# A change to a kernel

A Trainium2 kernel in Tile for eight cores. Each change is traced through the code before it is run; then its result is given, and at the end why.

## The inputs

From the reference program:

~~~python
kernel_name = 'mk_seq_postln_d1_jaxref_r4_ab91af'
_drawn_inputs = setup_float32
def setup_float32(seed: int=0):
    np.random.seed(seed)
    _w = jnp.asarray
    def _L0_attn_setup():
        import jax, jax.numpy as jnp
        import numpy as np
        H, HKV, HD = (16, 4, 128)
        def _rope(x, cos, sin):
            xr = x.reshape(*x.shape[:-1], HD // 2, 2)
            a, b = (xr[..., 0], xr[..., 1])
            c = cos[None, :, None, :]
            s = sin[None, :, None, :]
            return jnp.stack([a * c - b * s, a * s + b * c], axis=-1).reshape(x.shape)
        key = jax.random.key(0)
        ks = jax.random.split(key, 5)
        B, T, C = (2, 512, 512)
        std = 0.02
        return {'x': jax.random.normal(ks[0], (B, T, C), jnp.float32), 'Wq': jax.random.normal(ks[1], (C, H * HD), jnp.float32) * std, 'bq': jnp.zeros((H * HD,), jnp.float32), 'Wk': jax.random.normal(ks[2], (C, HKV * HD), jnp.float32) * std, 'bk': jnp.zeros((HKV * HD,), jnp.float32), 'Wv': jax.random.normal(ks[3], (C, HKV * HD), jnp.float32) * std, 'bv': jnp.zeros((HKV * HD,), jnp.float32), 'Wo': jax.random.normal(ks[4], (H * HD, C), jnp.float32) * std, 'bo': jnp.zeros((C,), jnp.float32)}
    _L0_attn_in = _L0_attn_setup()
    def _L0_ffn_setup():
        import jax, jax.numpy as jnp
        import numpy as np
        TOP_K = 8
        CAPACITY = 256
        key = jax.random.key(0)
        k1, k2, k3, k4 = jax.random.split(key, 4)
        B, S, H, E, I = (2, 256, 512, 64, 192)
        hidden_states = jax.random.normal(k1, (B, S, H), dtype=jnp.float32)
        router_weight = jax.random.normal(k2, (E, H), dtype=jnp.float32) * 0.02
        gate_up_proj = jax.random.normal(k3, (E, H, 2 * I), dtype=jnp.float32) * 0.02
        down_proj = jax.random.normal(k4, (E, I, H), dtype=jnp.float32) * 0.02
        return {'hidden_states': hidden_states, 'router_weight': router_weight, 'gate_up_proj': gate_up_proj, 'down_proj': down_proj}
    _L0_ffn_in = _L0_ffn_setup()
    _d = {'L0_attn_x': _L0_attn_in['x'], 'L0_attn_Wq': _L0_attn_in['Wq'], 'L0_attn_bq': _L0_attn_in['bq'], 'L0_attn_Wk': _L0_attn_in['Wk'], 'L0_attn_bk': _L0_attn_in['bk'], 'L0_attn_Wv': _L0_attn_in['Wv'], 'L0_attn_bv': _L0_attn_in['bv'], 'L0_attn_Wo': _L0_attn_in['Wo'], 'L0_attn_bo': _L0_attn_in['bo'], 'L0_ffn_router_weight': _L0_ffn_in['router_weight'], 'L0_ffn_gate_up_proj': _L0_ffn_in['gate_up_proj'], 'L0_ffn_down_proj': _L0_ffn_in['down_proj']}
    _x0 = _d['L0_attn_x']
    _d['L0_attn_x'] = jax.random.normal(jax.random.fold_in(jax.random.key(0), 1), (1, 2048, 512), dtype=_x0.dtype)
    del _x0
    return _d
def setup_float32(seed=0):
    import zlib
    import numpy as np
    out = dict(_drawn_inputs(seed))
    spreads = {'L0_attn_bq': (0.0, 0.8),
     'L0_attn_bk': (0.0, 0.8),
     'L0_attn_bv': (0.0, 0.1),
     'L0_attn_bo': (0.0, 0.1)}
    factors = {'L0_attn_Wq': 3.572,
     'L0_attn_Wk': 3.514,
     'L0_ffn_router_weight': 5.471,
     'L0_ffn_gate_up_proj': 4.936,
     'L0_ffn_down_proj': 4.934}
    for name, (base, spread) in spreads.items():
        noise = np.random.default_rng([zlib.crc32(name.encode()), seed]).standard_normal(out[name].shape)
        drawn = base * np.exp(spread * noise) if base else spread * noise
        out[name] = jnp.asarray(drawn.astype(out[name].dtype))
    for name, factor in factors.items():
        out[name] = (out[name] * factor).astype(out[name].dtype)
    return out
def setup_inputs():
    return {k: jnp.asarray(v).astype(jnp.bfloat16) for k, v in setup_float32(0).items()}
~~~

## The kernel

This version passes the check below.

~~~python
import contextlib
import ml_dtypes
import numpy as np
import concourse.bass as bass
from concourse import mybir
BF = mybir.dt.bfloat16
F32 = mybir.dt.float32
I32 = mybir.dt.int32
U32 = mybir.dt.uint32
FR = mybir.dt.float32r
KM = 64.0
A = mybir.ActivationFunctionType
O = mybir.AluOpType
X = mybir.AxisListType.X
G8 = [list(range(8))]
T, C, NB = 2048, 512, 16
def input_shard_spec():
    return {
        "L0_attn_Wk": (None, ("core_a", "core_b")),
        "L0_attn_bk": (("core_a", "core_b"),),
        "L0_attn_Wv": (None, ("core_a", "core_b")),
        "L0_attn_bv": (("core_a", "core_b"),),
        "L0_attn_Wq": (None, "hbm"),
        "L0_attn_bq": ("hbm",),
        "L0_ffn_gate_up_proj": (("core_a", "core_b", "hbm"), None, None),
        "L0_ffn_down_proj": (("core_a", "core_b", "hbm"), None, None),
    }
CONST = {}
def _consts():
    bf = ml_dtypes.bfloat16
    p = np.arange(128)
    cols = {}
    cols["ident"] = np.eye(128)
    cols["ustrict"] = (p[:, None] < p[None, :]).astype(float)
    cols["ones"] = np.ones((128, 128))
    cols["iota1"] = np.tile(np.arange(16.0)[None], (128, 1))
    cols["iota2"] = np.tile(np.arange(16.0)[None] + 1, (128, 1))
    cols["diag"] = (p[:, None] // 16 == np.arange(8)[None]).astype(float)
    cols["delta"] = (p[:, None] % 16 == np.arange(16)[None]).astype(float)
    b = np.arange(16)
    cols["bidx"] = np.tile(np.repeat(b, 1)[None].astype(float), (128, 1))
    off, out = {}, []
    pos = 0
    for k, v in cols.items():
        off[k] = (pos, v.shape[1])
        out.append(v)
        pos += v.shape[1]
    packed = np.concatenate(out, 1).astype(bf)
    pf = np.zeros((128, 2), np.float32)
    pf[:, 0] = p
    pf[:, 1] = 2048 + p
    d = np.arange(128)
    theta = (1.0 / 10000.0 ** (np.arange(0, 128, 2, dtype=np.float32) / np.float32(128))).astype(np.float32)
    fr = (np.arange(T, dtype=np.float32)[:, None] * theta[None, :]).astype(np.float32)
    cos = np.cos(fr.astype(np.float64)).T[d // 2]
    sin = np.sin(fr.astype(np.float64)).T[d // 2] * np.where(d % 2 == 0, -1.0, 1.0)[:, None]
    tab = np.stack([cos, sin], 1).astype(np.float32)
    tab = tab.reshape(128, 2, 4, 512).transpose(2, 0, 1, 3)
    return off, packed, pf, tab
def kernel(tc, ins, outs):
    nc = tc.nc
    off, packed, pf, tab = _consts()
    c_packed = nc.inline_tensor(packed, name="c_packed")
    c_pf = nc.inline_tensor(pf, name="c_pf")
    c_tab = nc.inline_tensor(np.ascontiguousarray(tab.reshape(4 * 128, 1024)), name="c_tab")
    c_idf = nc.inline_tensor(np.eye(128, dtype=np.float32), name="c_idf")
    x_d = ins["L0_attn_x"][0]
    out_d = outs[0][0]
    pid = nc.partition_id()
    x1_d = nc.dram_tensor("x1_d", [T, C], BF)
    y_d = nc.dram_tensor("y_d", [T + 128, C], BF)
    o_d = nc.dram_tensor("o_d", [T, C], BF)
    with tc.sbuf_pool(name="cst", bufs=1) as cst, tc.sbuf_pool(name="wk", bufs=2) as wk:
        def T1(shape, dt, name, tag=None):
            return cst.tile(shape, dt, name=name, tag=tag or name)
        x_sb = T1([128, NB, C], BF, "x_sb", tag="big0")
        xv = x_d.rearrange("(b p) c -> p b c", p=128)
        cp = T1([128, packed.shape[1]], BF, "cp")
        nc.scalar.dma_start(out=cp[:], in_=c_packed[:, :])
        tab_sb = T1([128, 4, 2, 512], F32, "tab_sb", tag="big1")
        for i in range(4):
            nc.sync.dma_start(out=x_sb[:, 4 * i:4 * i + 4, :], in_=xv[:, 4 * i:4 * i + 4, :])
            nc.sync.dma_start(out=tab_sb[:, i], in_=c_tab[128 * i:128 * i + 128, :].rearrange("p (s t) -> p s t", s=2))
        def cc(k):
            return cp[:, off[k][0]:off[k][0] + off[k][1]]
        ident = cc("ident")
        j = pid // 2
        wq = T1([128, 4, 2, 128], BF, "wq")
        wqv = ins["L0_attn_Wq"].rearrange("(a p) n -> p a n", p=128)
        wk_sb = T1([128, 4, 128], BF, "wk_sb")
        wv_sb = T1([128, 4, 128], BF, "wv_sb")
        nc.scalar.dma_start(out=wk_sb[:], in_=ins["L0_attn_Wk"].rearrange("(a p) n -> p a n", p=128))
        for i in range(2):
            nc.scalar.dma_start(out=wq[:, :, i, :], in_=wqv[:, :, bass.ds(j * 128 + 512 * i, 128)])
        nc.scalar.dma_start(out=wv_sb[:], in_=ins["L0_attn_Wv"].rearrange("(a p) n -> p a n", p=128))
        bqk = T1([128, 3], BF, "bqk")
        with nc.allow_non_contiguous_dma(reason="bias columns"):
            for i in range(2):
                nc.scalar.dma_start(out=bqk[:, i:i + 1], in_=ins["L0_attn_bq"][bass.ds(j * 128 + 512 * i, 128)].rearrange("(p o) -> p o", o=1))
            nc.scalar.dma_start(out=bqk[:, 2:3], in_=ins["L0_attn_bk"][:].rearrange("(p o) -> p o", o=1))
        bqkf = T1([128, 3], F32, "bqkf")
        nc.vector.tensor_copy(bqkf[:, 0:2], bqk[:, 0:2])
        nc.vector.tensor_scalar(bqkf[:, 2:3], bqk[:, 2:3], KM, None, op0=O.mult)
        bv = T1([128, 128], BF, "bv")
        nc.scalar.dma_start(out=bv[:], in_=ins["L0_attn_bv"][:].rearrange("(o n) -> o n", o=1).to_broadcast([128, 128]))
        idf = T1([128, 128], F32, "idf")
        nc.sync.dma_start(out=idf[:], in_=c_idf[:, :])
        bo = T1([128, C], BF, "bo")
        nc.sync.dma_start(out=bo[:], in_=ins["L0_attn_bo"][:].rearrange("(o n) -> o n", o=1).to_broadcast([128, C]))
        pfs = T1([128, 2], F32, "pfs")
        nc.sync.dma_start(out=pfs[:], in_=c_pf[:, :])
        rw = T1([64, C], BF, "rw")
        nc.sync.dma_start(out=rw[:], in_=ins["L0_ffn_router_weight"][:, :])
        xo = T1([128, 2, C], BF, "xo")
        for c in range(2):
            nc.sync.dma_start(out=xo[:, c, :], in_=x_d[bass.ds(pid * 128 + 1024 * c, 128), :])
        zt = T1([128, C], BF, "zt")
        nc.gpsimd.memset(zt[:], 0.0)
        zd = y_d[:, :].rearrange("(a p) c -> p a c", p=128)
        for a in range(17):
            nc.gpsimd.dma_start(out=zd[:, a, :], in_=zt[:])
        es = contextlib.ExitStack()
        at = es.enter_context(tc.sbuf_pool(name="at", bufs=2))
        wo = T1([128, 16, C], FR, "wo")
        wov = ins["L0_attn_Wo"].rearrange("(h p) n -> p h n", p=128)
        for h in range(0, 16, 4):
            wob = at.tile([128, 4, C], BF, name="wob", tag="p", bufs=3)
            nc.sync.dma_start(out=wob[:], in_=wov[:, h:h + 4, :])
            nc.gpsimd.tensor_copy(wo[:, h:h + 4, :], wob[:])
        xT = T1([128, 4, T], BF, "xT", tag="big2")
        kk = T1([128, 2, T], FR, "kk")
        vr = T1([128, NB, 130], FR, "vr")
        vl = T1([128, NB, 128], FR, "vl")
        ones32 = T1([128, 2 * NB], F32, "ones32")
        nc.vector.memset(ones32[:], 1.0)
        nc.vector.tensor_copy(vr[:, :, 128:130], ones32[:].rearrange("p (b o) -> p b o", o=2))
        osend = [None, None]
        wrT = T1([128, 4, 64], FR, "wrT")
        xb = T1([128, 2, C], F32, "xb")
        x1 = T1([128, 2, C], F32, "x1")
        x1b = T1([128, 2, C], BF, "x1b")
        msend = T1([128, 2, 8, 2, 8], BF, "msend")
        mrecv = T1([128, 2, 8, 16], BF, "mrecv")
        mhalf = T1([128, 1], F32, "mhalf")
        nc.vector.memset(mhalf[:], -0.5)
        SWAP = [i ^ 1 for i in range(32)]
        with tc.psum_pool(name="psS", bufs=2) as psS, tc.psum_pool(name="psV", bufs=2) as psV, tc.psum_pool(name="psM", bufs=2) as psM:
            def transpose_x(g):
                ps = psM.tile([128, 4, 256], BF, name="mi")
                for bb in range(2):
                    for a in range(4):
                        nc.tensor.transpose(ps[:, a, bb * 128:bb * 128 + 128], x_sb[:, 2 * g + bb, a * 128:a * 128 + 128], ident)
                if g % 2 == 0:
                    nc.vector.tensor_copy(xT[:, :, g * 256:g * 256 + 256], ps[:])
                else:
                    nc.scalar.copy(xT[:, :, g * 256:g * 256 + 256], ps[:])
            def proj(n, s):
                ps = psM.tile([128, 512], F32, name="mi")
                for a in range(4):
                    w = wq[:, a, s, :] if s < 2 else wk_sb[:, a, :]
                    nc.tensor.matmul(ps[:], lhsT=w, rhs=xT[:, a, n * 512:n * 512 + 512], start=(a == 0), stop=(a == 3))
                raw = at.tile([128, 512], F32, name="raw")
                nc.scalar.activation(raw[:], ps[:], A.Identity, bias=bqkf[:, s:s + 1], scale=1.0 if s < 2 else KM)
                sw = at.tile([128, 512], F32, name="sw")
                nc.vector.stream_shuffle(sw[:].bitcast(U32), raw[:].bitcast(U32), SWAP)
                nc.gpsimd.tensor_tensor(out=raw[:], in0=raw[:], in1=tab_sb[:, n, 0], op=O.mult)
                nc.vector.tensor_tensor(out=sw[:], in0=sw[:], in1=tab_sb[:, n, 1], op=O.mult)
                nc.vector.tensor_tensor(out=raw[:], in0=raw[:], in1=sw[:], op=O.add)
                if s < 2:
                    aa = at.tile([128, 2, 512], FR, name="aa", bufs=3)
                    nc.scalar.activation(aa[:, 0], raw[:], A.Copy, scale=1.0 - 1.0 / KM)
                    nc.vector.tensor_tensor(out=aa[:, 1], in0=raw[:], in1=aa[:, 0], op=O.subtract)
                    return aa
                b1 = kk[:, 0, n * 512:n * 512 + 512]
                nc.scalar.activation(b1, raw[:], A.Copy, scale=1.0 / KM)
                nc.vector.scalar_tensor_tensor(kk[:, 1, n * 512:n * 512 + 512], b1, -(KM - 1.0), raw[:], op0=O.mult, op1=O.add)
            def projv(n):
                ps = psM.tile([128, 4, 128], F32, name="mi")
                for t in range(4):
                    for a in range(4):
                        nc.tensor.matmul(ps[:, t, :], lhsT=xT[:, a, n * 512 + t * 128:n * 512 + t * 128 + 128], rhs=wv_sb[:, a, :], start=(a == 0), stop=(a == 3))
                vf = at.tile([128, 4, 128], F32, name="vf", tag="raw")
                nc.vector.tensor_tensor(out=vf[:], in0=ps[:], in1=bv[:].unsqueeze(1).to_broadcast([128, 4, 128]), op=O.add)
                nc.gpsimd.tensor_copy(vr[:, 4 * n:4 * n + 4, 0:128], vf[:])
                nc.gpsimd.tensor_tensor(out=vl[:, 4 * n:4 * n + 4, :], in0=vf[:], in1=vr[:, 4 * n:4 * n + 4, 0:128], op=O.subtract)
            def attn(n, i, aa):
                if osend[n // 2] is None:
                    osend[n // 2] = T1([128, 8, 2, 128], F32, f"osend{n // 2}", tag="osend")
                os = osend[n // 2]
                pv = [psV.tile([128, 2, 130], F32, name="pv") for _ in range(2)]
                started = [False, False]
                groups = [(2 * g, 2 * g + 1) for g in range(2 * n + 2)]
                def scores(g):
                    s = psS.tile([128, 2, 512], F32, name="s")
                    p = at.tile([128, 2, 512], FR, name="p", bufs=3)
                    for jj, kc in enumerate(groups[g]):
                        lo = max(0, kc - 4 * n) * 128
                        for u in range(2):
                            nc.tensor.matmul(s[:, jj, lo:512], lhsT=kk[:, u, kc * 128:kc * 128 + 128], rhs=aa[:, u, lo:512], start=(u == 0), stop=(u == 1))
                    if groups[g][0] < 4 * n:
                        nc.scalar.activation(p[:], s[:], A.Exp, scale=0.25)
                    else:
                        for jj, kc in enumerate(groups[g]):
                            lo = (kc - 4 * n) * 128
                            nc.scalar.activation(p[:, jj, lo:512], s[:, jj, lo:512], A.Exp, scale=0.25)
                            nc.gpsimd.affine_select(out=p[:, jj, lo:lo + 128], in_=p[:, jj, lo:lo + 128], pattern=[[1, 128]], compare_op=O.is_ge, fill=0.0, base=0, channel_multiplier=-1)
                    return p
                def pvmm(g, p):
                    for jj, kc in enumerate(groups[g]):
                        for t in range(max(0, kc - 4 * n), 4):
                            pp = p[:, jj, t * 128:t * 128 + 128]
                            nc.tensor.matmul(pv[t // 2][:, t % 2, :], lhsT=pp, rhs=vr[:, kc, :], start=not started[t // 2], stop=False, skip_group_check=True)
                            started[t // 2] = True
                            nc.tensor.matmul(pv[t // 2][:, t % 2, 0:128], lhsT=pp, rhs=vl[:, kc, :], start=False, stop=(kc == 4 * n + t), skip_group_check=True)
                prev = scores(0)
                for g in range(1, len(groups)):
                    cur = scores(g)
                    pvmm(g - 1, prev)
                    prev = cur
                pvmm(len(groups) - 1, prev)
                for h in range(2):
                    rec = wk.tile([128, 2, 1], F32, name="rec", bufs=4)
                    nc.vector.reciprocal(rec[:], pv[h][:, :, 128:129])
                    for u in range(2):
                        t = 4 * n + 2 * h + u
                        nc.vector.tensor_scalar(os[:, t % 8, i, :], pv[h][:, u, 0:128], rec[:, u, :], None, op0=O.mult)
            def setup_misc():
                ps = psM.tile([128, 4, 64], BF, name="mi")
                for a in range(4):
                    nc.tensor.transpose(ps[:, a, :], rw[:, a * 128:a * 128 + 128], ident[0:64, 0:64])
                nc.vector.tensor_copy(wrT[:], ps[:])
                nc.gpsimd.tensor_tensor(out=xb[:], in0=xo[:], in1=bo[:].unsqueeze(1).to_broadcast([128, 2, C]), op=O.add)
            def layernorm(dst, src):
                st = wk.tile([128, 6], F32, name="bst")
                nc.vector.bn_stats(st[:], src)
                mv = wk.tile([128, 2], F32, name="bmv")
                nc.vector.bn_aggr(mv[:], st[:])
                rs = wk.tile([128, 1], F32, name="brs")
                nc.vector.tensor_scalar(mv[:, 1:2], mv[:, 1:2], 1e-5, None, op0=O.add)
                nc.gpsimd.tensor_tensor(out=rs[:], in0=mv[:, 1:2], in1=mhalf[:], op=O.pow)
                nc.vector.tensor_scalar(dst, src, mv[:, 0:1], rs[:], op0=O.subtract, op1=O.mult)
            def post(c):
                orv = T1([128, 8, 256], F32, f"orecv{c}", tag="orecv")
                with tc.collective(replica_groups=G8, shared_outs=[orv[:]], sems=1) as col:
                    inc = col.remote_dma_broadcast_einops(orv[:], osend[c][:].rearrange("p s i d -> p s (i d)"), remote_sem=col.sems[0], rearrange="R p S f -> S p R f")
                    col.wait_inc(col.sems[0], inc, acquire=[orv[:]])
                oT = T1([128, 2, 16, 128], FR, f"oT{c}", tag="big0")
                for hh in range(4):
                    ps = psM.tile([128, 4, 128], F32, name="mi")
                    for m in range(4):
                        mm = hh * 4 + m
                        nc.tensor.transpose(ps[:, m, :], orv[:, mm // 2, (mm % 2) * 128:(mm % 2) * 128 + 128], idf[:])
                    nc.scalar.copy(oT[:, 0, hh * 4:hh * 4 + 4, :], ps[:])
                    nc.vector.tensor_tensor(out=oT[:, 1, hh * 4:hh * 4 + 4, :], in0=ps[:], in1=oT[:, 0, hh * 4:hh * 4 + 4, :], op=O.subtract)
                ps = psM.tile([128, 512], F32, name="mi")
                for mm in range(16):
                    r, i = mm // 2, mm % 2
                    h = 8 * (r % 2) + 4 * i + r // 2
                    for u in range(2):
                        nc.tensor.matmul(ps[:], lhsT=oT[:, u, mm, :], rhs=wo[:, h, :], start=(mm == 0 and u == 0), stop=(mm == 15 and u == 1))
                xp = wk.tile([128, C], F32, name="xp", tag="f32row")
                nc.vector.tensor_tensor(out=xp[:], in0=ps[:], in1=xb[:, c, :], op=O.add)
                layernorm(x1[:, c, :], xp[:])
                nc.gpsimd.tensor_copy(x1b[:, c, :], x1[:, c, :])
                ps = psM.tile([128, 4, 128], F32, name="mi")
                for a in range(4):
                    nc.tensor.transpose(ps[:, a, :], x1[:, c, a * 128:a * 128 + 128], idf[:])
                x1T = at.tile([128, 2, 4, 128], FR, name="x1T", tag="p", bufs=3)
                nc.scalar.copy(x1T[:, 0], ps[:])
                nc.vector.tensor_tensor(out=x1T[:, 1], in0=ps[:], in1=x1T[:, 0], op=O.subtract)
                psl = psM.tile([128, 64], F32, name="mi")
                for a in range(4):
                    for u in range(2):
                        nc.tensor.matmul(psl[:], lhsT=x1T[:, u, a, :], rhs=wrT[:, a, :], start=(a == 0 and u == 0), stop=(a == 3 and u == 1))
                lg = wk.tile([128, 64], F32, name="lg")
                nc.vector.tensor_copy(lg[:], psl[:])
                mx = wk.tile([128, 8], F32, name="mx")
                nc.vector.max(mx[:], lg[:])
                rep = wk.tile([128, 64], F32, name="rep")
                nc.vector.match_replace(rep[:], mx[:], lg[:], -3.0e38)
                msk = wk.tile([128, 64], F32, name="msk")
                nc.vector.tensor_tensor(out=msk[:], in0=rep[:], in1=lg[:], op=O.not_equal)
                nmx = wk.tile([128, 1], F32, name="nmx")
                nc.vector.tensor_scalar(nmx[:], mx[:, 0:1], -1.0, None, op0=O.mult)
                ex = wk.tile([128, 64], F32, name="ex")
                nc.scalar.activation(ex[:], lg[:], A.Exp, bias=nmx[:])
                sm = wk.tile([128, 1], F32, name="sm")
                wex = wk.tile([128, 64], F32, name="wex")
                nc.vector.scalar_tensor_tensor(wex[:], ex[:], 1.0, msk[:], op0=O.mult, op1=O.mult, accum_out=sm[:])
                rsm = wk.tile([128, 1], F32, name="rsm")
                nc.vector.reciprocal(rsm[:], sm[:])
                nc.vector.tensor_copy(msend[:, c, :, 0, :], msk[:].rearrange("p (s e) -> p s e", s=8))
                nc.vector.tensor_scalar(msend[:, c, :, 1, :], wex[:].rearrange("p (s e) -> p s e", s=8), rsm[:], None, op0=O.mult)
                xdst = x1_d[c * 1024:(c + 1) * 1024, :]
                with tc.collective(replica_groups=G8, shared_outs=[mrecv[:, c], xdst], sems=2) as col:
                    inc0 = col.remote_dma_broadcast_einops(mrecv[:, c], msend[:, c].rearrange("p s k e -> p s (k e)"), remote_sem=col.sems[0], rearrange="R p S f -> S p R f")
                    inc1 = col.remote_dma_broadcast_einops(xdst, x1b[:, c, :], remote_sem=col.sems[1], repeat="R p f -> S (R p) f")
                    col.wait_inc(col.sems[0], inc0, acquire=[mrecv[:, c]])
                    col.wait_inc(col.sems[1], inc1, acquire=[xdst])
            for n in range(4):
                if n == 0:
                    for g in range(8):
                        transpose_x(g)
                proj(n, 2)
                projv(n)
                a0 = proj(n, 0)
                attn(n, 0, a0)
                a1 = proj(n, 1)
                attn(n, 1, a1)
                if n == 0:
                    setup_misc()
                if n == 1:
                    post(0)
                if n == 3:
                    wgu0 = T1([128, 4, 4, 384], BF, "wgu0", tag="kk")
                    wgu1 = T1([128, 4, 4, 384], BF, "wgu1", tag="big1")
                    wd = T1([128, 2, 8, C], BF, "wd", tag="big2")
                    for e in range(8):
                        nc.sync.dma_start(out=(wgu0, wgu1)[e // 4][:, e % 4], in_=ins["L0_ffn_gate_up_proj"][e].rearrange("(a p) f -> p a f", p=128))
                    nc.sync.dma_start(out=wd[:, 0], in_=ins["L0_ffn_down_proj"][:, 0:128, :].rearrange("e p f -> p e f"))
                    nc.sync.dma_start(out=wd[0:64, 1], in_=ins["L0_ffn_down_proj"][:, 128:192, :].rearrange("e p f -> p e f"))
                    post(1)
        es.close()
        ex = es.enter_context(tc.sbuf_pool(name="ex", bufs=2))
        idxg = ex.tile([128, 2, 8], I32, name="idxg")
        idxs = ex.tile([128, 2, 8], I32, name="idxs")
        wS = ex.tile([128, 2, 8], F32, name="wS")
        D = ex.tile([128, 4, 16], F32, name="D")
        with tc.psum_pool(name="psR", bufs=1) as psR:
            psD = psR.tile([128, 4, 128], F32, name="psD")
            for c in range(2):
                psP = psR.tile([128, 8, 8], F32, name=f"psP{c}")
                def M(b):
                    return mrecv[:, b[0] // 8, b[0] % 8:b[0] % 8 + b[1], 0:8]
                nc.tensor.matmul(psP[:], lhsT=cc("ustrict"), rhs=M((8 * c, 8)), start=True, stop=False, skip_group_check=True)
                ops = []
                for d in range(1, 8 * c + 8):
                    lo = max(8 * c, d)
                    s0, s1 = lo - d, 8 * c + 8 - d
                    cuts = sorted({s0, s1} | ({8} if s0 < 8 < s1 else set()))
                    for u, v in zip(cuts[:-1], cuts[1:]):
                        ops.append((u + d - 8 * c, u, v - u))
                for q, (o0, u, n) in enumerate(ops):
                    nc.tensor.matmul(psP[:, o0:o0 + n, :], lhsT=cc("ones"), rhs=M((u, n)), start=False, stop=(q == len(ops) - 1), skip_group_check=True)
                pi = ex.tile([128, 64], I32, name="pi")
                nc.vector.tensor_copy(pi[:], psP[:].rearrange("p b e -> p (b e)"))
                ii = ex.tile([128, 64], I32, name="ii")
                nc.vector.tensor_single_scalar(ii[:], pi[:], 15, O.bitwise_and)
                ji = ex.tile([128, 64], I32, name="ji")
                nc.vector.tensor_single_scalar(ji[:], pi[:], 4, O.arith_shift_right)
                ib = ex.tile([128, 64], BF, name="ib")
                nc.vector.tensor_copy(ib[:], ii[:])
                jb = ex.tile([128, 64], BF, name="jb")
                nc.vector.scalar_tensor_tensor(jb[:].rearrange("p (b e) -> p b e", b=8), ji[:].rearrange("p (b e) -> p b e", b=8), 1.0, mrecv[:, c, :, 0:8], op0=O.add, op1=O.mult)
                ohi = ex.tile([128, 64, 16], BF, name="ohi", tag="f32row")
                nc.vector.tensor_tensor(out=ohi[:], in0=ib[:].unsqueeze(2).to_broadcast([128, 64, 16]), in1=cc("iota1").unsqueeze(1).to_broadcast([128, 64, 16]), op=O.is_equal)
                R = ex.tile([128, 8, 4, 128], BF, name="R", bufs=1)
                RV = R[:].rearrange("p b q (e j) -> p b q e j", e=8)
                for b in range(8):
                    nc.vector.tensor_tensor(out=RV[:, b, 2], in0=jb[:, 8 * b:8 * b + 8].unsqueeze(2).to_broadcast([128, 8, 16]), in1=cc("iota2").unsqueeze(1).to_broadcast([128, 8, 16]), op=O.is_equal)
                    nc.gpsimd.tensor_tensor(out=RV[:, b, 3], in0=RV[:, b, 2], in1=mrecv[:, c, b, 8:16].unsqueeze(2).to_broadcast([128, 8, 16]), op=O.mult)
                nc.vector.tensor_scalar(R[:, :, 0, :], R[:, :, 2, :], pfs[:, 0:1], None, op0=O.mult)
                for b in range(8):
                    nc.vector.tensor_scalar(R[:, b, 1, :], R[:, b, 2, :], float(8 * c + b), None, op0=O.mult)
                for b in range(8):
                    nc.tensor.matmul(psD[:].rearrange("p q n -> p (q n)"), lhsT=ohi[:, 8 * b:8 * b + 8, :].rearrange("p e i -> p (e i)"), rhs=R[:, b].rearrange("p q n -> p (q n)"), start=(c == 0 and b == 0), stop=(c == 1 and b == 7))
            Dm = ex.tile([128, 4, 8, 16], F32, name="Dm")
            nc.vector.tensor_tensor(out=Dm[:].rearrange("p q e j -> p (q e) j"), in0=psD[:].rearrange("p q (e j) -> p (q e) j", e=8), in1=cc("diag").unsqueeze(1).unsqueeze(3).to_broadcast([128, 4, 8, 16]).rearrange("p q e j -> p (q e) j") if False else T1diag(nc, tc, ex, cc), op=O.mult)
            nc.vector.tensor_reduce(out=D[:], in_=Dm[:].rearrange("p q e j -> p q j e"), axis=X, op=O.add)
            L = ex.tile([128, 64, 16], BF, name="L")
            nc.vector.tensor_tensor(out=L[:], in0=D[:].rearrange("p q j -> p (q j)").unsqueeze(2).to_broadcast([128, 64, 16]), in1=cc("delta").unsqueeze(1).to_broadcast([128, 64, 16]), op=O.mult)
            psI = psR.tile([128, 4, 2, 8], F32, name="psI")
            for q in range(4):
                for jh in range(2):
                    nc.tensor.matmul(psI[:, q, jh, :], lhsT=L[:, q * 16 + jh * 8:q * 16 + jh * 8 + 8, :].rearrange("p j i -> p (j i)"), rhs=cc("diag"), start=True, stop=True)
            I4 = ex.tile([128, 4, 16], F32, name="I4")
            nc.vector.tensor_copy(I4[:], psI[:].rearrange("p q h e -> p q (h e)"))
            tok = ex.tile([128, 16], F32, name="tok")
            nc.vector.scalar_tensor_tensor(tok[:], I4[:, 1, :], 128.0, I4[:, 0, :], op0=O.mult, op1=O.add)
            nc.vector.tensor_copy(idxg[:].rearrange("p h e -> p (h e)"), tok[:])
            t2 = ex.tile([128, 16], F32, name="t2")
            nc.vector.tensor_scalar(t2[:], I4[:, 2, :], 1.0, -1.0, op0=O.subtract, op1=O.mult)
            t3 = ex.tile([128, 16], F32, name="t3")
            nc.vector.scalar_tensor_tensor(t3[:], t2[:], pfs[:, 1:2], tok[:], op0=O.mult, op1=O.add)
            nc.vector.tensor_copy(idxs[:].rearrange("p h e -> p (h e)"), t3[:])
            nc.vector.tensor_copy(wS[:].rearrange("p h e -> p (h e)"), I4[:, 3, :])
        with tc.psum_pool(name="psE", bufs=2) as psE:
            for e in range(8):
                xeT = ex.tile([128, 4, 256], BF, name="xeT")
                pst = psE.tile([128, 4, 256], BF, name="pst")
                for jh in range(2):
                    xg = ex.tile([128, C], BF, name="xg", bufs=4)
                    nc.gpsimd.indirect_dma_start(out=xg[:], out_offset=None, in_=x1_d[:, :], in_offset=bass.IndirectOffsetOnAxis(ap=idxg[:, jh, e:e + 1].bitcast(U32), axis=0))
                    for a in range(4):
                        nc.tensor.transpose(pst[:, a, jh * 128:jh * 128 + 128], xg[:, a * 128:a * 128 + 128], ident)
                nc.vector.tensor_copy(xeT[:], pst[:])
                pg0 = psE.tile([128, 2, 256], F32, name="pg0")
                pg1 = psE.tile([64, 2, 256], F32, name="pg1")
                for dst, f0, m in ((pg0[:, 0, :], 0, 128), (pg0[:, 1, :], 192, 128), (pg1[:, 0, :], 128, 64), (pg1[:, 1, :], 320, 64)):
                    for a in range(4):
                        nc.tensor.matmul(dst, lhsT=(wgu0, wgu1)[e // 4][:, e % 4, a, f0:f0 + m], rhs=xeT[:, a, :], start=(a == 0), stop=(a == 3))
                hs0 = ex.tile([128, 256], BF, name="hs0")
                hs1 = ex.tile([64, 256], BF, name="hs1")
                h0 = ex.tile([128, 256], BF, name="h0")
                h1 = ex.tile([64, 256], BF, name="h1")
                nc.scalar.activation(hs0[:], pg0[:, 0, :], A.Silu)
                nc.vector.tensor_tensor(out=h0[:], in0=pg0[:, 1, :], in1=hs0[:], op=O.mult)
                nc.scalar.activation(hs1[:], pg1[:, 0, :], A.Silu)
                nc.vector.tensor_tensor(out=h1[:], in0=pg1[:, 1, :], in1=hs1[:], op=O.mult)
                for jh in range(2):
                    py = psE.tile([128, C], F32, name="py")
                    nc.tensor.matmul(py[:], lhsT=h0[:, jh * 128:jh * 128 + 128], rhs=wd[:, 0, e, :], start=True, stop=False)
                    nc.tensor.matmul(py[:], lhsT=h1[:, jh * 128:jh * 128 + 128], rhs=wd[0:64, 1, e, :], start=False, stop=True)
                    ys = ex.tile([128, C], BF, name="ys", bufs=4)
                    nc.scalar.activation(ys[:], py[:], A.Copy, scale=wS[:, jh, e:e + 1])
                    nc.gpsimd.indirect_dma_start(out=y_d[:, :], out_offset=bass.IndirectOffsetOnAxis(ap=idxs[:, jh, e:e + 1].bitcast(U32), axis=0), in_=ys[:], in_offset=None, compute_op=O.add)
        with tc.psum_pool(name="psF", bufs=2) as psF:
            yr = T1([128, 2, 8, C], BF, "yr", tag="big0")
            ydst = [o_d[c * 1024:(c + 1) * 1024, :] for c in range(2)]
            with tc.collective(replica_groups=G8, shared_outs=[yr[:]], sems=2) as col:
                for c in range(2):
                    inc = col.remote_dma_broadcast_einops(yr[:, c], y_d[c * 1024:(c + 1) * 1024, :], remote_sem=col.sems[c], rearrange="R (S p) f -> S p R f")
                for c in range(2):
                    col.wait_inc(col.sems[c], inc, acquire=[yr[:, c]])
            ob = ex.tile([128, 2, C], BF, name="ob")
            for c in range(2):
                ps = psF.tile([128, C], F32, name="psy")
                for r in range(8):
                    nc.tensor.matmul(ps[:], lhsT=ident, rhs=yr[:, c, r, :], start=(r == 0), stop=(r == 7))
                z = ex.tile([128, C], F32, name="z", tag="f32row")
                nc.vector.tensor_tensor(out=z[:], in0=ps[:], in1=x1[:, c, :], op=O.add)
                st = ex.tile([128, 6], F32, name="bst")
                nc.vector.bn_stats(st[:], z[:])
                mv = ex.tile([128, 2], F32, name="bmv")
                nc.vector.bn_aggr(mv[:], st[:])
                rs = ex.tile([128, 1], F32, name="brs")
                nc.vector.tensor_scalar(mv[:, 1:2], mv[:, 1:2], 1e-5, None, op0=O.add)
                nc.gpsimd.tensor_tensor(out=rs[:], in0=mv[:, 1:2], in1=mhalf[:], op=O.pow)
                nc.vector.tensor_scalar(ob[:, c, :], z[:], mv[:, 0:1], rs[:], op0=O.subtract, op1=O.mult)
            with tc.collective(replica_groups=G8, shared_outs=ydst, sems=2) as col:
                for c in range(2):
                    inc = col.remote_dma_broadcast_einops(ydst[c], ob[:, c, :], remote_sem=col.sems[c], repeat="R p f -> S (R p) f")
                for c in range(2):
                    col.wait_inc(col.sems[c], inc, acquire=[ydst[c]])
            for c in range(2):
                nc.sync.dma_start(out=out_d[c * 1024:(c + 1) * 1024, :], in_=ydst[c])
        es.close()
def T1diag(nc, tc, ex, cc):
    t = ex.tile([128, 32, 16], BF, name="diagx")
    for q in range(4):
        nc.gpsimd.tensor_copy(t[:, 8 * q:8 * q + 8, :], cc("diag").unsqueeze(2).to_broadcast([128, 8, 16]))
    return t[:]
~~~

## The check

Each version is built for the chip and then run in the instruction-level simulator with its race detector on. The run must end, and the outputs must be finite and agree with the reference within bounds. A version can fail by a data race, a semaphore race, a deadlock, NaN or inf, wrong values, a read of memory that it has not written, or a refusal by the build. The simulator fills memory that was never written with NaN and refuses most reads of bytes that still belong to an earlier tile. Tile gives a tile its slot at its first write; tiles of one tag take their slots in the order in which the code first writes them, while other ready work may be reordered; a deadlock over slots is found when the kernel is built.

## Change 1, to the kernel above

~~~diff
--- before.py
+++ after.py
@@ -129,11 +129,13 @@
             nc.gpsimd.tensor_copy(wo[:, h:h + 4, :], wob[:])
         xT = T1([128, 4, T], BF, "xT", tag="big2")
         kk = T1([128, 2, T], FR, "kk")
-        vr = T1([128, NB, 130], FR, "vr")
-        vl = T1([128, NB, 128], FR, "vl")
-        ones32 = T1([128, 2 * NB], F32, "ones32")
+        vr = T1([128, NB, 128], FR, "vr")
+        ones32 = T1([128, 128], F32, "ones32")
         nc.vector.memset(ones32[:], 1.0)
-        nc.vector.tensor_copy(vr[:, :, 128:130], ones32[:].rearrange("p (b o) -> p b o", o=2))
+        onesr = T1([128, 128], FR, "onesr")
+        nc.vector.tensor_copy(onesr[:], ones32[:])
+        onesw = T1([128, 512], F32, "onesw")
+        nc.gpsimd.memset(onesw[:], 1.0)
         osend = [None, None]
         wrT = T1([128, 4, 64], FR, "wrT")
         xb = T1([128, 2, C], F32, "xb")
@@ -179,17 +181,17 @@
                 for t in range(4):
                     for a in range(4):
                         nc.tensor.matmul(ps[:, t, :], lhsT=xT[:, a, n * 512 + t * 128:n * 512 + t * 128 + 128], rhs=wv_sb[:, a, :], start=(a == 0), stop=(a == 3))
-                vf = at.tile([128, 4, 128], F32, name="vf", tag="raw")
-                nc.vector.tensor_tensor(out=vf[:], in0=ps[:], in1=bv[:].unsqueeze(1).to_broadcast([128, 4, 128]), op=O.add)
-                nc.gpsimd.tensor_copy(vr[:, 4 * n:4 * n + 4, 0:128], vf[:])
-                nc.gpsimd.tensor_tensor(out=vl[:, 4 * n:4 * n + 4, :], in0=vf[:], in1=vr[:, 4 * n:4 * n + 4, 0:128], op=O.subtract)
-            def attn(n, i, aa):
+                nc.vector.tensor_tensor(out=vr[:, 4 * n:4 * n + 4, :], in0=ps[:], in1=bv[:].unsqueeze(1).to_broadcast([128, 4, 128]), op=O.add)
+            def attn(n, i, aa, fillers):
                 if osend[n // 2] is None:
-                    osend[n // 2] = T1([128, 8, 2, 128], F32, f"osend{n // 2}", tag="osend")
+                    osend[n // 2] = T1([128, 8, 2, 128], FR, f"osend{n // 2}", tag="osend")
                 os = osend[n // 2]
-                pv = [psV.tile([128, 2, 130], F32, name="pv") for _ in range(2)]
-                started = [False, False]
-                groups = [(2 * g, 2 * g + 1) for g in range(2 * n + 2)]
+                pv = psV.tile([128, 512], F32, name="pv")
+                acc = at.tile([128, 2, 512], F32, name="acc", bufs=1)
+                accr = at.tile([128, 2, 512], FR, name="accr", bufs=1)
+                nc.gpsimd.memset(acc[:, 1, 0:128], 0.0)
+                ng = 2 * n + 2
+                groups = [(4 * n, 4 * n + 1), (4 * n + 2, 4 * n + 3)] + [(2 * g, 2 * g + 1) for g in range(2 * n)]
                 def scores(g):
                     s = psS.tile([128, 2, 512], F32, name="s")
                     p = at.tile([128, 2, 512], FR, name="p", bufs=3)
@@ -197,7 +199,7 @@
                         lo = max(0, kc - 4 * n) * 128
                         for u in range(2):
                             nc.tensor.matmul(s[:, jj, lo:512], lhsT=kk[:, u, kc * 128:kc * 128 + 128], rhs=aa[:, u, lo:512], start=(u == 0), stop=(u == 1))
-                    if groups[g][0] < 4 * n:
+                    if g >= 2:
                         nc.scalar.activation(p[:], s[:], A.Exp, scale=0.25)
                     else:
                         for jj, kc in enumerate(groups[g]):
@@ -207,23 +209,38 @@
                     return p
                 def pvmm(g, p):
                     for jj, kc in enumerate(groups[g]):
-                        for t in range(max(0, kc - 4 * n), 4):
-                            pp = p[:, jj, t * 128:t * 128 + 128]
-                            nc.tensor.matmul(pv[t // 2][:, t % 2, :], lhsT=pp, rhs=vr[:, kc, :], start=not started[t // 2], stop=False, skip_group_check=True)
-                            started[t // 2] = True
-                            nc.tensor.matmul(pv[t // 2][:, t % 2, 0:128], lhsT=pp, rhs=vl[:, kc, :], start=False, stop=(kc == 4 * n + t), skip_group_check=True)
-                prev = scores(0)
-                for g in range(1, len(groups)):
-                    cur = scores(g)
-                    pvmm(g - 1, prev)
-                    prev = cur
-                pvmm(len(groups) - 1, prev)
-                for h in range(2):
-                    rec = wk.tile([128, 2, 1], F32, name="rec", bufs=4)
-                    nc.vector.reciprocal(rec[:], pv[h][:, :, 128:129])
-                    for u in range(2):
-                        t = 4 * n + 2 * h + u
-                        nc.vector.tensor_scalar(os[:, t % 8, i, :], pv[h][:, u, 0:128], rec[:, u, :], None, op0=O.mult)
+                        lo = max(0, kc - 4 * n) * 128
+                        nc.tensor.matmul(pv[:, lo:512], lhsT=vr[:, kc, :], rhs=p[:, jj, lo:512], start=(g == 0 and jj == 0), stop=(g == ng - 1 and jj == 1), skip_group_check=True)
+                    last = accr if g == ng - 1 else acc
+                    if g == 0:
+                        nc.vector.tensor_copy(acc[:, 0, :], p[:, 0, :])
+                        nc.vector.tensor_copy(acc[:, 1, 128:512], p[:, 1, 128:512])
+                    elif g == 1:
+                        nc.vector.tensor_tensor(out=acc[:, 0, 256:512], in0=acc[:, 0, 256:512], in1=p[:, 0, 256:512], op=O.add)
+                        nc.vector.tensor_tensor(out=acc[:, 1, 384:512], in0=acc[:, 1, 384:512], in1=p[:, 1, 384:512], op=O.add)
+                        if last is accr:
+                            nc.vector.tensor_copy(accr[:], acc[:])
+                    else:
+                        nc.vector.tensor_tensor(out=last[:], in0=acc[:], in1=p[:], op=O.add)
+                ps_ = [scores(0), scores(1)]
+                for g in range(2, ng):
+                    ps_.append(scores(g))
+                    pvmm(g - 2, ps_[g - 2])
+                    if fillers:
+                        fillers.pop(0)()
+                for g in range(ng - 2, ng):
+                    pvmm(g, ps_[g])
+                    if fillers and n == 0:
+                        fillers.pop(0)()
+                while fillers:
+                    fillers.pop(0)()
+                lp = psM.tile([128, 512], F32, name="mi")
+                for jj in range(2):
+                    nc.tensor.matmul(lp[:], lhsT=onesr[:], rhs=accr[:, jj, :], start=(jj == 0), stop=(jj == 1))
+                ls = at.tile([128, 512], F32, name="ls")
+                nc.scalar.copy(ls[:], lp[:])
+                nc.gpsimd.tensor_tensor(out=ls[:], in0=onesw[:], in1=ls[:], op=O.divide)
+                nc.vector.tensor_tensor(out=os[:, (4 * n) % 8:(4 * n) % 8 + 4, i, :], in0=pv[:].rearrange("p (t q) -> p t q", t=4), in1=ls[:].rearrange("p (t q) -> p t q", t=4), op=O.mult)
             def setup_misc():
                 ps = psM.tile([128, 4, 64], BF, name="mi")
                 for a in range(4):
@@ -240,24 +257,15 @@
                 nc.gpsimd.tensor_tensor(out=rs[:], in0=mv[:, 1:2], in1=mhalf[:], op=O.pow)
                 nc.vector.tensor_scalar(dst, src, mv[:, 0:1], rs[:], op0=O.subtract, op1=O.mult)
             def post(c):
-                orv = T1([128, 8, 256], F32, f"orecv{c}", tag="orecv")
+                orv = T1([128, 8, 256], FR, f"orecv{c}", tag="orecv")
                 with tc.collective(replica_groups=G8, shared_outs=[orv[:]], sems=1) as col:
                     inc = col.remote_dma_broadcast_einops(orv[:], osend[c][:].rearrange("p s i d -> p s (i d)"), remote_sem=col.sems[0], rearrange="R p S f -> S p R f")
                     col.wait_inc(col.sems[0], inc, acquire=[orv[:]])
-                oT = T1([128, 2, 16, 128], FR, f"oT{c}", tag="big0")
-                for hh in range(4):
-                    ps = psM.tile([128, 4, 128], F32, name="mi")
-                    for m in range(4):
-                        mm = hh * 4 + m
-                        nc.tensor.transpose(ps[:, m, :], orv[:, mm // 2, (mm % 2) * 128:(mm % 2) * 128 + 128], idf[:])
-                    nc.scalar.copy(oT[:, 0, hh * 4:hh * 4 + 4, :], ps[:])
-                    nc.vector.tensor_tensor(out=oT[:, 1, hh * 4:hh * 4 + 4, :], in0=ps[:], in1=oT[:, 0, hh * 4:hh * 4 + 4, :], op=O.subtract)
                 ps = psM.tile([128, 512], F32, name="mi")
                 for mm in range(16):
                     r, i = mm // 2, mm % 2
                     h = 8 * (r % 2) + 4 * i + r // 2
-                    for u in range(2):
-                        nc.tensor.matmul(ps[:], lhsT=oT[:, u, mm, :], rhs=wo[:, h, :], start=(mm == 0 and u == 0), stop=(mm == 15 and u == 1))
+                    nc.tensor.matmul(ps[:], lhsT=orv[:, r, i * 128:i * 128 + 128], rhs=wo[:, h, :], start=(mm == 0), stop=(mm == 15))
                 xp = wk.tile([128, C], F32, name="xp", tag="f32row")
                 nc.vector.tensor_tensor(out=xp[:], in0=ps[:], in1=xb[:, c, :], op=O.add)
                 layernorm(x1[:, c, :], xp[:])
@@ -297,29 +305,36 @@
                     inc1 = col.remote_dma_broadcast_einops(xdst, x1b[:, c, :], remote_sem=col.sems[1], repeat="R p f -> S (R p) f")
                     col.wait_inc(col.sems[0], inc0, acquire=[mrecv[:, c]])
                     col.wait_inc(col.sems[1], inc1, acquire=[xdst])
+            def load_experts():
+                wl = {}
+                wgu0 = T1([128, 4, 4, 384], BF, "wgu0", tag="kk")
+                wgu1 = T1([128, 4, 4, 384], BF, "wgu1", tag="big1")
+                wd = T1([128, 2, 8, C], BF, "wd", tag="big2")
+                for e in range(8):
+                    nc.sync.dma_start(out=(wgu0, wgu1)[e // 4][:, e % 4], in_=ins["L0_ffn_gate_up_proj"][e].rearrange("(a p) f -> p a f", p=128))
+                nc.sync.dma_start(out=wd[:, 0], in_=ins["L0_ffn_down_proj"][:, 0:128, :].rearrange("e p f -> p e f"))
+                nc.sync.dma_start(out=wd[0:64, 1], in_=ins["L0_ffn_down_proj"][:, 128:192, :].rearrange("e p f -> p e f"))
+                return wgu0, wgu1, wd
+            st = {}
+            def prj(n, i):
+                st[n, i] = proj(n, i)
+            for g in range(8):
+                transpose_x(g)
+            proj(0, 2)
+            projv(0)
+            prj(0, 0)
             for n in range(4):
+                attn(n, 0, st[n, 0], [lambda n=n: prj(n, 1)])
+                nxt = []
+                if n < 3:
+                    nxt = [lambda n=n: proj(n + 1, 2), lambda n=n: projv(n + 1), lambda n=n: prj(n + 1, 0)]
                 if n == 0:
-                    for g in range(8):
-                        transpose_x(g)
-                proj(n, 2)
-                projv(n)
-                a0 = proj(n, 0)
-                attn(n, 0, a0)
-                a1 = proj(n, 1)
-                attn(n, 1, a1)
-                if n == 0:
-                    setup_misc()
-                if n == 1:
-                    post(0)
-                if n == 3:
-                    wgu0 = T1([128, 4, 4, 384], BF, "wgu0", tag="kk")
-                    wgu1 = T1([128, 4, 4, 384], BF, "wgu1", tag="big1")
-                    wd = T1([128, 2, 8, C], BF, "wd", tag="big2")
-                    for e in range(8):
-                        nc.sync.dma_start(out=(wgu0, wgu1)[e // 4][:, e % 4], in_=ins["L0_ffn_gate_up_proj"][e].rearrange("(a p) f -> p a f", p=128))
-                    nc.sync.dma_start(out=wd[:, 0], in_=ins["L0_ffn_down_proj"][:, 0:128, :].rearrange("e p f -> p e f"))
-                    nc.sync.dma_start(out=wd[0:64, 1], in_=ins["L0_ffn_down_proj"][:, 128:192, :].rearrange("e p f -> p e f"))
-                    post(1)
+                    nxt.append(setup_misc)
+                if n == 2:
+                    nxt.append(lambda: post(0))
+                attn(n, 1, st[n, 1], nxt)
+            wgu0, wgu1, wd = load_experts()
+            post(1)
         es.close()
         ex = es.enter_context(tc.sbuf_pool(name="ex", bufs=2))
         idxg = ex.tile([128, 2, 8], I32, name="idxg")
~~~

### Trace

1. Hunks in order.
- Setup: `vr` goes from [128,16,130] to [128,16,128] FR, and `vl` is gone. `ones32` becomes [128,128]; `onesr` (FR) and `onesw` (F32) are new.
- `projv`: `vf` is gone, and the bias add writes `vr` directly.
- `attn` head: `osend` is FR, there is one `pv` [128,512], new `acc`/`accr` with bufs=1, and the diagonal groups come first.
- `scores`: the full-group test is `g >= 2`.
- `pvmm`: swapped operands and vector sums into `acc`. The tail has two scores ahead, fillers, `lp`, `ls`, divide and multiply.
- `post`: `orv` is FR, `oT` and its transposes are gone, one matmul per head.
- Driver: `load_experts`, `prj`, fillers. `post(0)` moves into attn(2,1).

2. Setup. The old `vr[:, :, 128:130]` ones columns have no reader left, because the denominator now comes from `onesr`. `ones32` is filled by memset before the copy to `onesr`, and `onesw` is filled by a gpsimd memset on SBUF. Closed.

3. `projv`. Input 0 is PSUM and input 1 is the SBUF `bv`, so only one tensor comes from PSUM. The output is `vr[:, 4n:4n+4, :]`, shape [128,4,128]. Key blocks 4n..4n+3 are written before attn(n,·) reads them: `projv(0)` precedes the loop, and `projv(n + 1)` is a filler of attn(n,1). The rounding remainder of V is no longer kept; see step 11.

4. `scores`, n=0: groups (0,1),(2,3), ng=2, both diagonal. For n=3: (12,13),(14,15),(0,1)…(10,11), ng=8. For g>=2, `max(0, kc - 4 * n)` is 0, so `s` and `p` are fully written. For g=0 the `lo` values are 0 and 128; for g=1 they are 256 and 384. These are the only diagonal groups, so the branch `g >= 2` is exact.

5. Is unwritten `p` or `acc` read? At g=0, `acc[:, 0, :]` takes `p[:, 0, :]` (lo=0). `acc[:, 1, 128:512]` takes the written part, and `nc.gpsimd.memset(acc[:, 1, 0:128], 0.0)` supplies the rest. At g=1 the adds cover 256:512 and 384:512, exactly what was written. At n=0, g=1, `accr` is copied from a complete `acc`. At n=1, g=3 the final add writes the whole `accr`. Closed.

6. PSUM. `pv` is one bank. Its first matmul is kc=4n, columns 0:512, start true. The clear and the write cover the whole output, and every later start is false. No second group opens in that bank. Totals: psS 2 tiles of 2 banks = 4, psV 2, psM 2; 8 banks. `lp` takes a psM slot and uses start on jj=0 only.

7. Algebra. lhsT=`vr` [key,d] and rhs=`p` [key,q] give [d,q]. `lp` with all-ones lhsT gives the key sum on every partition for each q, so `ls` has the same [d,q] shape. `nc.gpsimd.tensor_tensor(... op=O.divide)` has both inputs in SBUF, since `ls` was copied there by ScalarE. The final multiply takes `pv` from PSUM and `ls` from SBUF. For odd n the destination is blocks 4..7, for even n 0..3. After the exchange `orv` is [d, R, (i q)], so `orv[:, r, i*128:...]` is already the needed lhsT [d,q], with `wo[:, h, :]` [d,c]. Dropping the transpose is right, and the h formula is untouched.

8. Slots of `p` (3): scores(0), (1), (2) fill them, then pvmm(0) frees one before scores(3). All earlier `wob` uses end in gpsimd copies. In attn(2,1), ng=6: fillers run at g=2,3,4,5, and post(0) is the one at g=5, after pvmm(3). Live are p4 and p5, so `x1T` takes the third slot and is released after the logits. `aa` (3): aa(n,0), aa(n,1), aa(n+1,0); the next, aa(n+1,1), comes in attn(n+1,0), after aa(n,0) has been read. `acc` and `accr` with one buffer are each finished inside one attn.

9. `osend` has tag "osend" in a pool with bufs=1. osend1 is first written at the end of attn(2,0), while osend0's last reader is the exchange in post(0), traced in attn(2,1). Is this a cycle? The osend1 write waits for the exchange. The exchange needs the osend0 writes from attn(0..1,·) and the first tile of "orecv". It does not read osend1, `pv`, `ls` or any psM tile of n=2. Its own inputs are complete before attn(2,0) finishes, so it can be scheduled ahead of the blocked multiply as ready work. Meanwhile attn(2,0) holds one `pv` and attn(2,1) the other; the third waits, but the exchange does not wait on it. Order within tag osend stays 0 then 1. No cycle is seen, unless a collective is held behind everything traced before it, which no printed line shows.

10. orecv: `orv` 1 follows post(0)'s matmuls. `xb` is made by `setup_misc` in attn(0,1), before post(0). `load_experts` comes after every attn, so kk, tab_sb and xT are no longer read, and wgu0 (12288 B), wgu1 and wd fit their slots. `yr` follows `x_sb` in big0. The dictionary `st` is rebound only after its last use, and `layernorm` has its own local `st`.

Space: removing `vl` saves 8192 B while `onesw`, `onesr`, the larger `ones32`, `acc`, `accr` and `ls` add about 15 KB. cst is about 149300, wk about 7100, and at is 12288+12288+4096·5=45056. The sum is about 201500 of about 212800, a margin of about 11 KB.

11. Two less certain points. First, `osend` and `orv` are now float32r. The Trainium skill (DMA: Bandwidth & Descriptors) says a float32r source is read as float32, so a float32r destination counts as a cast, allowed only on the GpSimd path. The issuing engine of `remote_dma_broadcast_einops` is not printed, so a refusal is possible but not shown.

Second, precision: V, the attention output and the denominator each get a single float32r rounding. `p` was already rounded so, but its rounding used to enter numerator and denominator alike; it still does, except for the final rounding of `accr`. The error reaches the router logits, where a near tie for eighth place could flip a token and move positions at capacity. The q/k compensation and the hi/lo split of `x1T` stay. A few flips touch single rows by a small expert weight; the bound is not printed.

12. Weighing. Riskiest new access: the osend1 write before post(0) in program order, closed by the exchange reading only `osend[c]` of c=0. No certain fault was found. What remains is altered rounding before top-8, a float32r remote copy, and scheduler treatment of the collective, in that order. The forecast is a pass with moderate confidence.

Verdict before the run: it passes the check (chance of passing: 60 in 100).

### Result

The version was refused by the build.

~~~text
AssertionError: tensor_tensor on nc.gpsimd: divide with in0 dt.float32, in1 dt.float32 and out dt.float32 has no Pool-engine datapath: with a floating-point out the Pool engine runs only pow, or add, subtract and mult on floating-point inputs (neuron-cc: NCC_IBIR766 "the Pool engine only supports pow/add/subtract/mult for float TensorTensor", or NCC_IXCG966 / NCC_IXCG083 when in0 is a 32- or 64-bit integer); use nc.vector.tensor_tensor
~~~

## Trying a fix

The message refuses a `divide` in `tensor_tensor` on `nc.gpsimd` with both inputs and the output float32: with a floating-point output that engine runs only pow, add, subtract and mult. The change's line `nc.gpsimd.tensor_tensor(out=ls[:], in0=onesw[:], in1=ls[:], op=O.divide)` has exactly those types, since `onesw` and `ls` are F32 tiles. Step 7 checked only that both inputs lie in SBUF, which holds but leaves the operation unchecked. A repair must supply 1/`ls` on an engine that can compute it. `nc.vector.reciprocal` is already used on `sm` in `post`, and needs no tile of ones, so `onesw` and its memset go too. No other printed line divides; the remaining float `tensor_tensor` calls on `nc.gpsimd` use mult, add or pow.

~~~diff
--- before.py
+++ after.py
@@ -135,6 +135,4 @@
         onesr = T1([128, 128], FR, "onesr")
         nc.vector.tensor_copy(onesr[:], ones32[:])
-        onesw = T1([128, 512], F32, "onesw")
-        nc.gpsimd.memset(onesw[:], 1.0)
         osend = [None, None]
         wrT = T1([128, 4, 64], FR, "wrT")
@@ -240,5 +238,5 @@
                 ls = at.tile([128, 512], F32, name="ls")
                 nc.scalar.copy(ls[:], lp[:])
-                nc.gpsimd.tensor_tensor(out=ls[:], in0=onesw[:], in1=ls[:], op=O.divide)
+                nc.vector.reciprocal(ls[:], ls[:])
                 nc.vector.tensor_tensor(out=os[:, (4 * n) % 8:(4 * n) % 8 + 4, i, :], in0=pv[:].rearrange("p (t q) -> p t q", t=4), in1=ls[:].rearrange("p (t q) -> p t q", t=4), op=O.mult)
             def setup_misc():
~~~

The reciprocal reads and writes the whole F32 `ls` in SBUF, and the final multiply follows it, so the refusal closes. Removing `onesw` frees 2048 bytes per partition and leaves no reader. Three older risks stay hidden behind the build error: the float32r remote copy, the `osend` slot whose last reader is traced after the next tile's first write, and single float32r roundings before the top-8 choice. Together they keep the odds moderate. Chance of passing: 60 in 100.

The patched version passed the check.

The run confirms the cause: with the reciprocal on the Vector engine the build accepts the kernel and the check passes, though the patched version was not run on a chip. The patch cures the fault and keeps the rest of the change. It gives up having this step on the Pool engine. Its reciprocal could likely read `lp` directly and spare `nc.scalar.copy(ls[:], lp[:])`; no run tested that.

## Why change 1 failed

The rule that decides the case comes from the message: on the Pool engine a `tensor_tensor` with a floating-point output is limited to a short list of operations, wherever its operands lie. Before the change the softmax denominator was inverted by `nc.vector.reciprocal(rec[:], pv[h][:, :, 128:129])`, on the Vector engine, so the rule never came into play there.

On a chip. The build refuses this version, so no program exists and nothing reaches a chip.

The trace in hindsight. Step 7 went wrong. It quoted `nc.gpsimd.tensor_tensor(... op=O.divide)` and closed it with "has both inputs in SBUF". That tests the memory of the operands and assumes that the engine has a divide. The printed code gave a reason to ask: every gpsimd `tensor_tensor` in the passing kernel uses mult, subtract, add or pow, and even the layernorm scale is written as a pow with `mhalf`. Step 12 inherits the slip: its list of what remains leaves out the divide, which alone decided the result.

Step 11 feared a refusal from the float32r remote copy. `osend` and `orv` are still FR in the patched version, so that copy is accepted by the check, and the rounding that the step worried about stayed within the bound.

Step 9 left open whether the first write of osend1, traced before the exchange in `post(0)`, could deadlock. The patched version keeps that order and builds, so its conclusion that there is no cycle holds.

Step 8 also holds: for n=2 the filler list has four entries, popped at g=2 to 5, which puts `post(0)` at g=5, after `pvmm` of group 3.

To carry over. When a change adds an elementwise instruction on the Pool engine, check the operation itself and the dtypes as well as the memory of its operands: for a `tensor_tensor` with a float output the message allows only pow, add, subtract and mult.
